# Reordering the per-group steps of the token phase on the tensor and vector engines

A Trainium2 kernel in raw Bass, reviewed for correctness before it was run.

## The reference

~~~python
import numpy as np
import jax
import jax.numpy as jnp
def _softmax(x, axis=-1):
    return jax.nn.softmax(x, axis=axis)
def _gelu(x):
    return jax.nn.gelu(x, approximate=True)
def _silu(x):
    return jax.nn.silu(x)
def _sigmoid(x):
    return jax.nn.sigmoid(x)
def _layernorm(x, axis=-1, eps=1e-05):
    m = jnp.mean(x, axis=axis, keepdims=True)
    v = jnp.var(x, axis=axis, keepdims=True)
    return (x - m) / jnp.sqrt(v + eps)
def _scatter_add(tgt, idx, src, axis=0):
    return tgt.at[idx].add(src)
def _segment_sum(src, seg, n):
    return jax.ops.segment_sum(src, seg, n)
kernel_name = 'mk_vit_tower_d1_tok_img512_r4_a7b2cb'
def setup_inputs(seed: int=0):
    np.random.seed(seed)
    _w = jnp.asarray
    def _rec_inputs():
        import jax
        import jax.numpy as jnp
        _rk = jax.random.key(seed)
        x = -0.000190493 + 0.999948 * jax.random.normal(jax.random.fold_in(_rk, 1), (64, 2, 104, 104), jnp.float32)
        return x
    x = _rec_inputs()
    def _L0_tok_setup():
        import jax, jax.numpy as jnp
        import numpy as np
        HP = 4
        PATCH = 8
        EPS = 1e-07
        def _shifts(x):
            h, w = (x.shape[2], x.shape[3])
            pad2 = ((0, 0), (0, 0))
            left_up = jnp.pad(x[:, :, HP:, :w - HP], pad2 + ((0, HP), (HP, 0)))
            right_up = jnp.pad(x[:, :, HP:, HP:], pad2 + ((0, HP), (0, HP)))
            left_down = jnp.pad(x[:, :, :h - HP, :w - HP], pad2 + ((HP, 0), (HP, 0)))
            right_down = jnp.pad(x[:, :, :h - HP, HP:], pad2 + ((HP, 0), (0, HP)))
            return (left_up, right_up, left_down, right_down)
        key = jax.random.key(seed)
        k1, k2, k3, k4 = jax.random.split(key, 4)
        B, C, S = (128, 2, 104)
        embed_dim = 128
        x = jax.random.normal(k1, (B, C, S, S), dtype=jnp.float32)
        gamma = 1.0 + 0.05 * jax.random.normal(k2, (10, S, S), dtype=jnp.float32)
        beta = 0.05 * jax.random.normal(k3, (10, S, S), dtype=jnp.float32)
        W = 0.02 * jax.random.normal(k4, (embed_dim, 10, PATCH, PATCH), dtype=jnp.float32)
        b = jnp.zeros((embed_dim,), dtype=jnp.float32)
        return {'x': x, 'gamma': gamma, 'beta': beta, 'W': W, 'b': b}
    _L0_tok_all = _L0_tok_setup()
    _L0_tok_in = {k: v for k, v in _L0_tok_all.items() if k in ('gamma', 'beta', 'W', 'b')}
    del _L0_tok_all
    def _L0_attn_setup():
        import jax, jax.numpy as jnp
        import numpy as np
        B, S, D = (2, 512, 128)
        H = 8
        G = 4
        LAMBDA_INIT = 0.2
        EPS = 1e-05
        key = jax.random.key(seed)
        ks = jax.random.split(key, 16)
        n = jax.random.normal
        return {'x': n(ks[0], (B, S, D), jnp.float32), 'K1_w': n(ks[1], (D, D), jnp.float32) * 0.02, 'K1_b': n(ks[2], (D,), jnp.float32) * 0.02, 'Q1_w': n(ks[3], (D, D), jnp.float32) * 0.02, 'K2_w': n(ks[4], (D, D), jnp.float32) * 0.02, 'K2_b': n(ks[5], (D,), jnp.float32) * 0.02, 'Q2_w': n(ks[6], (D, D), jnp.float32) * 0.02, 'V_w': n(ks[7], (D, D), jnp.float32) * 0.02, 'lambda_q1': n(ks[8], (H, 1), jnp.float32), 'lambda_k1': n(ks[9], (H, 1), jnp.float32), 'lambda_q2': n(ks[10], (H, 1), jnp.float32), 'lambda_k2': n(ks[11], (H, 1), jnp.float32), 'gn_w': jnp.ones((D,), jnp.float32), 'gn_b': jnp.zeros((D,), jnp.float32), 'out_w': n(ks[12], (D, D), jnp.float32) * 0.02, 'out_b': n(ks[13], (D,), jnp.float32) * 0.02}
    _L0_attn_all = _L0_attn_setup()
    _L0_attn_in = {k: v for k, v in _L0_attn_all.items() if k in ('K1_w', 'K1_b', 'Q1_w', 'K2_w', 'K2_b', 'Q2_w', 'V_w', 'lambda_q1', 'lambda_k1', 'lambda_q2', 'lambda_k2', 'gn_w', 'gn_b', 'out_w', 'out_b')}
    del _L0_attn_all
    def _L0_ffn_setup():
        import jax, jax.numpy as jnp
        import numpy as np
        K = 2
        key = jax.random.key(seed)
        k1, k2, k3, k4 = jax.random.split(key, 4)
        B, L, D, H, E = (8, 256, 128, 256, 16)
        x = jax.random.normal(k1, (B, L, D), dtype=jnp.float32)
        W_gate = jax.random.normal(k2, (D, E), dtype=jnp.float32) * 0.02
        W1 = jax.random.normal(k3, (E, D, H), dtype=jnp.float32) * 0.02
        W2 = jax.random.normal(k4, (E, H, D), dtype=jnp.float32) * 0.02
        return {'x': x, 'W_gate': W_gate, 'W1': W1, 'W2': W2}
    _L0_ffn_all = _L0_ffn_setup()
    _L0_ffn_in = {k: v for k, v in _L0_ffn_all.items() if k in ('W_gate', 'W1', 'W2')}
    del _L0_ffn_all
    return {'x': x, 'L0_tok_gamma': _L0_tok_in['gamma'], 'L0_tok_beta': _L0_tok_in['beta'], 'L0_tok_W': _L0_tok_in['W'], 'L0_tok_b': _L0_tok_in['b'], 'L0_attn_K1_w': _L0_attn_in['K1_w'], 'L0_attn_K1_b': _L0_attn_in['K1_b'], 'L0_attn_Q1_w': _L0_attn_in['Q1_w'], 'L0_attn_K2_w': _L0_attn_in['K2_w'], 'L0_attn_K2_b': _L0_attn_in['K2_b'], 'L0_attn_Q2_w': _L0_attn_in['Q2_w'], 'L0_attn_V_w': _L0_attn_in['V_w'], 'L0_attn_lambda_q1': _L0_attn_in['lambda_q1'], 'L0_attn_lambda_k1': _L0_attn_in['lambda_k1'], 'L0_attn_lambda_q2': _L0_attn_in['lambda_q2'], 'L0_attn_lambda_k2': _L0_attn_in['lambda_k2'], 'L0_attn_gn_w': _L0_attn_in['gn_w'], 'L0_attn_gn_b': _L0_attn_in['gn_b'], 'L0_attn_out_w': _L0_attn_in['out_w'], 'L0_attn_out_b': _L0_attn_in['out_b'], 'L0_ffn_W_gate': _L0_ffn_in['W_gate'], 'L0_ffn_W1': _L0_ffn_in['W1'], 'L0_ffn_W2': _L0_ffn_in['W2']}
def reference(x, L0_tok_gamma, L0_tok_beta, L0_tok_W, L0_tok_b, L0_attn_K1_w, L0_attn_K1_b, L0_attn_Q1_w, L0_attn_K2_w, L0_attn_K2_b, L0_attn_Q2_w, L0_attn_V_w, L0_attn_lambda_q1, L0_attn_lambda_k1, L0_attn_lambda_q2, L0_attn_lambda_k2, L0_attn_gn_w, L0_attn_gn_b, L0_attn_out_w, L0_attn_out_b, L0_ffn_W_gate, L0_ffn_W1, L0_ffn_W2):
    import jax
    import jax.numpy as jnp
    def _L0_tok_ref(x, gamma, beta, W, b):
        import jax, jax.numpy as jnp
        import numpy as np
        HP = 4
        PATCH = 8
        EPS = 1e-07
        def _shifts(x):
            h, w = (x.shape[2], x.shape[3])
            pad2 = ((0, 0), (0, 0))
            left_up = jnp.pad(x[:, :, HP:, :w - HP], pad2 + ((0, HP), (HP, 0)))
            right_up = jnp.pad(x[:, :, HP:, HP:], pad2 + ((0, HP), (0, HP)))
            left_down = jnp.pad(x[:, :, :h - HP, :w - HP], pad2 + ((HP, 0), (HP, 0)))
            right_down = jnp.pad(x[:, :, :h - HP, HP:], pad2 + ((HP, 0), (0, HP)))
            return (left_up, right_up, left_down, right_down)
        lu, ru, ld, rd = _shifts(x)
        concat = jnp.concatenate((x, lu, ru, ld, rd), axis=1)
        mean = jnp.mean(concat, axis=(1, 2, 3), keepdims=True)
        var = jnp.var(concat, axis=(1, 2, 3), keepdims=True)
        normed = (concat - mean) * jax.lax.rsqrt(var + EPS)
        normed = normed * gamma[None] + beta[None]
        y = jax.lax.conv_general_dilated(normed, W, window_strides=(PATCH, PATCH), padding='VALID', dimension_numbers=('NCHW', 'OIHW', 'NCHW'))
        y = y + b[None, :, None, None]
        B, E = (y.shape[0], y.shape[1])
        y = y.reshape(B, E, -1).transpose(0, 2, 1)
        return y
    def _L0_attn_ref(x, K1_w, K1_b, Q1_w, K2_w, K2_b, Q2_w, V_w, lambda_q1, lambda_k1, lambda_q2, lambda_k2, gn_w, gn_b, out_w, out_b):
        import jax, jax.numpy as jnp
        import numpy as np
        B, S, D = (2, 512, 128)
        H = 8
        G = 4
        LAMBDA_INIT = 0.2
        EPS = 1e-05
        b, s, d = x.shape
        hd = d // H
        def heads(t):
            return t.reshape(b, s, H, hd).transpose(0, 2, 1, 3)
        q1 = heads(x @ Q1_w.T)
        k1 = heads(x @ K1_w.T + K1_b)
        q2 = heads(x @ Q2_w.T)
        k2 = heads(x @ K2_w.T + K2_b)
        v = heads(x @ V_w.T)
        scale = hd ** 0.5
        a1 = jax.nn.softmax(jnp.einsum('bhqd,bhkd->bhqk', q1, k1) / scale, axis=-1)
        a2 = jax.nn.softmax(jnp.einsum('bhqd,bhkd->bhqk', q2, k2) / scale, axis=-1)
        lam = jnp.exp(lambda_q1 * lambda_k1) - jnp.exp(lambda_q2 * lambda_k2) + LAMBDA_INIT
        attn = a1 - lam.reshape(1, H, 1, 1) * a2
        o = jnp.einsum('bhqk,bhkd->bhqd', attn, v)
        o = o.transpose(0, 2, 1, 3).reshape(b, s, d)
        xc = o.transpose(0, 2, 1).reshape(b, G, d // G, s)
        mu = xc.mean(axis=(2, 3), keepdims=True)
        var = xc.var(axis=(2, 3), keepdims=True)
        xn = ((xc - mu) * jax.lax.rsqrt(var + EPS)).reshape(b, d, s)
        xn = xn * gn_w[None, :, None] + gn_b[None, :, None]
        y = xn.transpose(0, 2, 1) @ out_w.T + out_b
        return y
    def _L0_ffn_ref(x, W_gate, W1, W2):
        import jax, jax.numpy as jnp
        import numpy as np
        K = 2
        B, L, D = x.shape
        E = W_gate.shape[1]
        xf = x.reshape(-1, D)
        T = xf.shape[0]
        probs = jax.nn.softmax(xf @ W_gate, axis=-1)
        top_g, top_i = jax.lax.top_k(probs, K)
        gates = jnp.zeros((T, E), dtype=x.dtype).at[jnp.arange(T)[:, None], top_i].set(top_g)
        def step(y, params):
            W1e, W2e, ge = params
            h = jax.nn.gelu(xf @ W1e, approximate=False)
            return (y + ge[:, None] * (h @ W2e), None)
        y0 = jnp.zeros((T, D), dtype=x.dtype)
        y, _ = jax.lax.scan(step, y0, (W1, W2, gates.T))
        return y.reshape(B, L, D)
    h = _L0_tok_ref(x, L0_tok_gamma, L0_tok_beta, L0_tok_W, L0_tok_b)
    h = h + _L0_attn_ref(_layernorm(h, axis=-1), L0_attn_K1_w, L0_attn_K1_b, L0_attn_Q1_w, L0_attn_K2_w, L0_attn_K2_b, L0_attn_Q2_w, L0_attn_V_w, L0_attn_lambda_q1, L0_attn_lambda_k1, L0_attn_lambda_q2, L0_attn_lambda_k2, L0_attn_gn_w, L0_attn_gn_b, L0_attn_out_w, L0_attn_out_b)
    h = h + _L0_ffn_ref(_layernorm(h, axis=-1), L0_ffn_W_gate, L0_ffn_W1, L0_ffn_W2)
    return h
_drawn_inputs = setup_inputs
def setup_inputs(seed=0):
    import zlib
    import numpy as np
    out = dict(_drawn_inputs(seed))
    spreads = {'L0_tok_b': (0.0, 0.1), 'L0_attn_gn_w': (1.0, 0.2), 'L0_attn_gn_b': (0.0, 0.1)}
    factors = {'L0_attn_K1_w': 3.548,
     'L0_attn_K1_b': 8.0,
     'L0_attn_Q1_w': 3.614,
     'L0_attn_K2_w': 4.668,
     'L0_attn_K2_b': 8.0,
     'L0_attn_Q2_w': 4.569,
     'L0_ffn_W_gate': 7.171,
     'L0_ffn_W1': 6.777,
     'L0_ffn_W2': 6.561}
    for name, (base, spread) in spreads.items():
        noise = np.random.default_rng([zlib.crc32(name.encode()), seed]).standard_normal(out[name].shape)
        drawn = base * np.exp(spread * noise) if base else spread * noise
        out[name] = jnp.asarray(drawn.astype(out[name].dtype))
    for name, factor in factors.items():
        out[name] = (out[name] * factor).astype(out[name].dtype)
    return out
~~~

## The kernel before

This version passed the check below.

Parts that the change does not touch are left out, as marked.

~~~python
import concourse.bass as bass
from concourse import mybir
from concourse.bass import ds
from contextlib import ExitStack
F32 = mybir.dt.float32
BF16 = mybir.dt.bfloat16
U32 = mybir.dt.uint32
I32 = mybir.dt.int32
ALU = mybir.AluOpType
ACT = mybir.ActivationFunctionType
AX = mybir.AxisListType
B, C, S = 64, 2, 104
PATCH, HALF = 8, 4
NP = S // PATCH
NT = NP * NP
ND = NP + 1
V = 5
D = 128
GB = 8
NG = B // GB
GT = GB * NT
TT = 104
TPG = GT // TT
NTILES = NG * TPG
TOKENS = B * NT
IMG = PATCH * S
DPAD = IMG + S + IMG + HALF
# ... lines 28 to 48 left out
        body(b, b // 2, b % 2)
    with eng.Fori(first // 2, (n - last) // 2) as i:
        body(2 * i, i, 0)
        body(2 * i + 1, i, 1)
    for b in range(n - last, n):
        body(b, b // 2, b % 2)
def sb_of(nc, ctx, prefix):
    return lambda name, shape, dt=F32: ctx.enter_context(nc.sbuf_tensor(f"{prefix}_{name}", shape, dt))
def ps_of(nc, ctx, prefix):
    return lambda name, shape, dt=F32: ctx.enter_context(nc.psum_tensor(f"{prefix}_{name}", shape, dt))
def sem_of(nc, ctx, prefix):
    return lambda name: ctx.enter_context(nc.semaphore(f"{prefix}_{name}"))
def token_phase(nc, x, gamma, beta, tok_w, tok_b, edge_masks, ident, hid, xt):
    ctx = ExitStack()
    with ctx:
        sb, ps, sem = sb_of(nc, ctx, "t"), ps_of(nc, ctx, "t"), sem_of(nc, ctx, "t")
        raw_p = [sb(f"raw_p{u}", [GB * NP, C, IMG]) for u in range(2)]
        raw_d = [sb(f"raw_d{u}", [GB * ND, DPAD + S]) for u in range(2)]
        cols_p = sb("cols_p", [GB * NP, NP, C, PATCH, PATCH])
        cols_d = sb("cols_d", [GB * ND, ND, C, PATCH, PATCH])
        pat = [sb(f"pat{u}", [128, GB, NP, NP]) for u in range(2)]
        dia = [sb(f"dia{u}", [128, GB, ND, ND]) for u in range(2)]
        norm = sb("norm", [128, V, GB, NT])
        gam = sb("gam", [128, V, NT])
        bet = xt[:, 0:V * NT].rearrange("p (v n) -> p v n", v=V)
        w = sb("w", [128, V, D])
        bias = sb("bias", [TT, D])
        bias13 = sb("bias13", [TT, TPG, D])
        masks = sb("masks", [128, 2])
        ones = sb("ones", [128, 128])
        half = sb("half", [128, TPG])
        st = sb("st", [128, GB, V, 6])
        mv = sb("mv", [128, GB, 2])
        mm = sb("mm", [128, GB])
        ms = sb("ms", [128, GB, 2])
        var = sb("var", [128, GB])
        rstd = sb("rstd", [128, GB])
        shift = sb("shift", [128, GB])
        tst = sb("tst", [TT, TPG, 6])
        tmv = sb("tmv", [TT, TPG, 2])
        tvar = sb("tvar", [TT, TPG])
        trstd = sb("trstd", [TT, TPG])
        xl = [sb(f"xl{u}", [TT, 4, D]) for u in range(2)]
        tp = [ps(f"tp{i}", [128, 4, 128]) for i in range(4)]
        stp = ps("stp", [128, 512])
        yp = [ps(f"yp{i}", [128, 512]) for i in range(2)]
        xp = ps("xp", [128, 4, TT])
        s_const = sem("const")
        s_in = [sem("in0"), sem("in1")]
        s_init = sem("init")
        s_cols = sem("cols")
        s_tp = sem("tp")
        s_tpe = sem("tpe")
        s_stat = sem("stat")
        s_statp = sem("statp")
        s_var = sem("var")
        s_rstd = sem("rstd")
        s_shift = sem("shift")
        s_norm = sem("norm")
        s_gam = sem("gam")
        s_bet = sem("bet")
        s_rep = sem("rep")
        s_bt = sem("bt")
        s_bias = sem("bias")
        s_yp = sem("yp")
        s_y = sem("y")
        s_tvar = sem("tvar")
        s_trstd = sem("trstd")
        s_xl = sem("xl")
        s_xp = sem("xp")
        s_xpe = sem("xpe")
        s_ts = sem("ts")
        s_tmv = sem("tmv")
        s_pix = sem("pix")
        FILLS = 8
        XFILLS = 4
        PIX_LINKS = 6
        block = ctx.enter_context(nc.Block())
        @block.sync
        def _(sp):
            sp.dma_start(gam[:, :, :], gamma).then_inc(s_const, 16)
            sp.dma_start(bet[:, :, :], beta).then_inc(s_const, 16)
            sp.dma_start(w[:, :, :], tok_w).then_inc(s_const, 16)
            sp.dma_start(bias[:, :], tok_b).then_inc(s_const, 16)
            sp.dma_start(masks[:, :], edge_masks).then_inc(s_const, 16)
            sp.dma_start(ident[0][:, :], ident[1]).then_inc(s_const, 16)
            def load(g, i, u):
                if isinstance(g, int) and g < 2:
                    sp.wait_ge(s_init, 1)
                wait_count(sp, s_cols, 2, g - 2, 2)
                img = x[ds(g * GB, GB)] if not isinstance(g, int) else x[g * GB:(g + 1) * GB]
                for c in range(C):
                    sp.dma_start(raw_p[u][:, c, :], img[:, c].rearrange("b (p i) w -> b p (i w)", i=PATCH))\
                        .then_inc(s_in[u], 16)
                    o = HALF + c * IMG
                    sp.dma_start(raw_d[u][GB:GB * NP, o:o + IMG],
                                 img[:, c, HALF:S - HALF].rearrange("b (p i) w -> p b (i w)", i=PATCH))\
                        .then_inc(s_in[u], 16)
                    o = HALF + c * IMG
                    h = HALF * S
                    sp.dma_start(raw_d[u][0:GB, o + h:o + 2 * h],
                                 img[:, c, 0:HALF].rearrange("b i w -> b (i w)")).then_inc(s_in[u], 16)
                    sp.dma_start(raw_d[u][GB * NP:GB * ND, o:o + h],
                                 img[:, c, S - HALF:S].rearrange("b i w -> b (i w)")).then_inc(s_in[u], 16)
            rounds(sp, NG, 2, 0, load)
        LOADS = 16 * C * 4
        @block.gpsimd
        def _(pool):
            pool.memset(ones[:, :], 1.0 / 128.0)
            pool.memset(half[:, :], -0.5)
            pool.memset(raw_d[0][:, :], 0.0)
            pool.memset(raw_d[1][:, :], 0.0).then_inc(s_init, 1)
            pool.wait_ge(s_const, 96)
            def order(g, i, u):
                wait_value(pool, s_in[u], LOADS * (i + 1), s_const)
                wait_count(pool, s_tp, FILLS, g - 1, 4, met=s_const)
                for c in range(C):
                    ins = pool.tensor_copy(cols_p[:, :, c, :, :],
                                           raw_p[u][:, c, :].rearrange("p (i q j) -> p q i j", i=PATCH, j=PATCH))
                ins.then_inc(s_cols, 1)
                wait_count(pool, s_tp, FILLS, g - 1, FILLS, met=s_const)
                for c in range(C):
                    o = c * IMG
                    pool.tensor_copy(cols_d[:, 0:NP, c, :, :],
                                     raw_d[u][:, o:o + IMG].rearrange("p (i q j) -> p q i j", i=PATCH, j=PATCH))
                    o += S
                    ins = pool.tensor_copy(cols_d[:, NP, c, :, :],
                                           raw_d[u][:, o:o + IMG].rearrange("p (i w) -> p i w", w=S)[:, :, 0:PATCH])
                ins.then_inc(s_cols, 1)
            def image_power(g):
                wait_count(pool, s_var, 1, g, 1)
                wait_count(pool, s_norm, GB, g - 1, GB)
                pool.tensor_tensor(rstd[:, :], var[:, :], half[:, 0:GB], ALU.pow).then_inc(s_rstd, 1)
            def token_power(g):
                wait_count(pool, s_tvar, 1, g, 1)
                pool.tensor_tensor(trstd[:, :], tvar[:, :], half[0:TT, :], ALU.pow).then_inc(s_trstd, 1)
            def body(g, i, u):
                left = NG if not isinstance(g, int) else NG - g
                if left > 2:
                    order(g + 2, i + 1, u)
                if left > 1:
                    image_power(g + 1)
                token_power(g)
            order(0, 0, 0)
            order(1, 0, 1)
            image_power(0)
            rounds(pool, NG, 2, 2, body)
        def fills():
            for k in range(4):
                yield "p", 4 * k, min(4, NP - 4 * k)
            for k in range(4):
                yield "d", 4 * k, min(4, ND - 4 * k)
        @block.tensor
        def _(pe):
            pe.wait_ge(s_const, 96)
            pe.wait_ge(s_init, 1)
            def turn(g):
                for f, (kind, q0, n) in enumerate(fills()):
                    if f in (0, 4):
                        wait_count(pe, s_cols, 2, g, 1 + f // 4)
                    wait_count(pe, s_tpe, FILLS, g, f - 3)
                    cols, rows = (cols_p, GB * NP) if kind == "p" else (cols_d, GB * ND)
                    for q in range(n):
                        ins = pe.transpose(tp[f % 4][:, q, 0:rows],
                                           cols[:, q0 + q, :, :, :].rearrange("p c i j -> p (c i j)"),
                                           ident[0][0:rows, 0:rows])
                    ins.then_inc(s_tp, 1)
            def stats(g):
                wait_count(pe, s_stat, 1, g, 1)
                pe.matmul(stp[:, 0:2 * GB], ones[:, :], mv[:, :, :].rearrange("p b k -> p (b k)"),
                          start=True, stop=True).then_inc(s_statp, 1)
            def embed(g):
                for k in range(XFILLS):
                    wait_count(pe, s_y, XFILLS, g, k - 1)
                    for t in range(4 * k, min(4 * k + 4, TPG)):
                        wait_count(pe, s_gam, GB, g, -(-TT * (t + 1) // NT))
                        for v in range(V):
                            ins = pe.matmul(yp[k % 2][0:TT, (t - 4 * k) * D:(t - 4 * k + 1) * D],
                                            norm[:, v, :, :].rearrange("p b n -> p (b n)")[:, t * TT:(t + 1) * TT],
                                            w[:, v, :], start=v == 0, stop=v == V - 1)
                    ins.then_inc(s_yp, 1)
            def turn_normed(g):
                for k in range(XFILLS):
                    wait_count(pe, s_xl, XFILLS, g, k + 1)
                    wait_count(pe, s_xpe, XFILLS, g, k)
                    for t in range(4 * k, min(4 * k + 4, TPG)):
                        ins = pe.transpose(xp[:, t - 4 * k, :], xl[k % 2][:, t - 4 * k, :], ident[0][0:TT, 0:TT])
                    ins.then_inc(s_xp, 1)
            def body(g, i, u):
                left = NG if not isinstance(g, int) else NG - g
                if left > 1:
                    stats(g + 1)
                embed(g)
                if left > 2:
                    turn(g + 2)
                turn_normed(g)
            for v in range(V):
                ins = pe.matmul(yp[0][:, 0:NT], w[:, v, :], bet[:, v, :], start=v == 0, stop=v == V - 1)
            ins.then_inc(s_bet, 1)
            pe.wait_ge(s_rep, 1)
            for t in range(TPG):
                ins = pe.transpose(tp[t // 4][0:TT, t % 4, :],
                                   norm[:, 0, :, :].rearrange("p b n -> p (b n)")[:, t * TT:(t + 1) * TT],
                                   ident[0][:, :])
            ins.then_inc(s_bt, 1)
            pe.wait_ge(s_bias, 1)
            turn(0)
            turn(1)
            stats(0)
            rounds(pe, NG, 2, 2, body)
        @block.scalar
        def _(act):
            act.wait_ge(s_const, 96)
            def evict(g, u):
                wait_count(act, s_gam, GB, g - 2, GB)
                for f, (kind, q0, n) in enumerate(fills()):
                    wait_count(act, s_tp, FILLS, g, f + 1)
                    src = tp[f % 4]
                    if kind == "p":
                        ins = act.activation(pat[u][:, :, :, q0:q0 + n].rearrange("p b a q -> p q (b a)"),
                                             src[:, 0:n, 0:GB * NP], ACT.Copy)
                    else:
                        out = dia[u][:, :, :, :].rearrange("p b a q -> p q a b")
                        src = src[:, :, 0:GB * ND].rearrange("p q (a b) -> p q a b", b=GB)
                        lo, hi = q0, q0 + n
                        if lo == 0:
                            act.activation(out[:, 0], src[:, 0], ACT.Copy, scale=masks[:, 0:1])
                            lo = 1
                        if hi == ND:
                            act.activation(out[:, NP], src[:, NP - q0], ACT.Copy, scale=masks[:, 1:2])
                            hi = NP
                        ins = act.activation(out[:, lo:hi], src[:, lo - q0:hi - q0], ACT.Copy)
                    ins.then_inc(s_tpe, 1)
            def normalise(g, u):
                wait_count(act, s_shift, 1, g, 1)
                for b in range(GB):
                    for buf in (pat[u], dia[u]):
                        ins = act.activation(buf[:, b, :, :], buf[:, b, :, :], ACT.Identity,
                                             bias=shift[:, b:b + 1], scale=rstd[:, b:b + 1])
                    ins.then_inc(s_norm, 1)
            def body(g, i, u):
                normalise(g, u)
                if not (isinstance(g, int) and g + 2 >= NG):
                    evict(g + 2, u)
                for k in range(XFILLS):
                    wait_count(act, s_xp, XFILLS, g, k + 1)
                    n = min(4, TPG - 4 * k)
                    act.activation(xt[:, ds(g * GT + 4 * k * TT, n * TT)].rearrange("p (t n) -> p t n", n=TT),
                                   xp[:, 0:n, :], ACT.Copy).then_inc(s_xpe, 1)
            evict(0, 0)
            evict(1, 1)
            rounds(act, NG, 2, 2, body)
        @block.vector
        def _(dve):
            dve.wait_ge(s_const, 96)
            def pixel_stats(g, u, link):
                wait_count(dve, s_tpe, FILLS, g, FILLS, met=s_const)
                for b in range(GB):
                    dve.bn_stats(st[:, b, 0, :], pat[u][:, b, :, :].rearrange("p a q -> p (a q)"))
                    for v, (r, c) in enumerate(((1, 0), (1, 1), (0, 0), (0, 1))):
                        ins = dve.bn_stats(st[:, b, v + 1, :], dia[u][:, b, r:r + NP, c:c + NP])
                link(ins, met=s_const)
                for b in range(GB):
                    ins = dve.bn_aggr(mv[:, b, :], st[:, b, :, :].rearrange("p v k -> p (v k)"))
                link(ins)
                link(dve.tensor_tensor(mm[:, :], mv[:, :, 0], mv[:, :, 0], ALU.mult))
                dve.tensor_tensor(mv[:, :, 1], mv[:, :, 1], mm[:, :], ALU.add).then_inc(s_stat, 1)
            def pixel_var(g, link):
                wait_count(dve, s_statp, 1, g, 1)
                link(dve.tensor_copy(ms[:, :, :].rearrange("p b k -> p (b k)"), stp[:, 0:2 * GB]))
                link(dve.tensor_tensor(mm[:, :], ms[:, :, 0], ms[:, :, 0], ALU.mult))
                link(dve.tensor_tensor(mm[:, :], ms[:, :, 1], mm[:, :], ALU.subtract))
                dve.tensor_scalar(var[:, :], mm[:, :], 0.0, 1e-7, ALU.max, ALU.add).then_inc(s_var, 1)
            def pixel_shift(g):
                wait_count(dve, s_rstd, 1, g, 1)
                dve.scalar_tensor_tensor(out=shift[:, :], in0=ms[:, :, 0], scalar=-1.0, in1=rstd[:, :],
                                         op0=ALU.mult, op1=ALU.mult).then_inc(s_shift, 1)
            def times_gamma(g, u):
                wait_count(dve, s_yp, XFILLS, g - 1, XFILLS)
                for b in range(GB):
                    wait_count(dve, s_norm, GB, g, b + 1)
                    out = norm[:, :, b, :].rearrange("p v (a q) -> p v a q", q=NP)
                    gm = gam[:, :, :].rearrange("p v (a q) -> p v a q", q=NP)
                    dve.tensor_tensor(out[:, 0], pat[u][:, b, :, :], gm[:, 0], ALU.mult)
                    for v, (r, c) in enumerate(((1, 0), (1, 1), (0, 0), (0, 1))):
                        ins = dve.tensor_tensor(out[:, v + 1], dia[u][:, b, r:r + NP, c:c + NP], gm[:, v + 1], ALU.mult)
                    ins.then_inc(s_gam, 1)
            def put(g):
                for k in range(XFILLS + 2):
                    if k < XFILLS:
                        n = min(4, TPG - 4 * k)
                        wait_count(dve, s_yp, XFILLS, g, k + 1)
                        dve.tensor_tensor(hid[:, ds(g * TPG + 4 * k, n), :],
                                          yp[k % 2][0:TT, 0:n * D].rearrange("p (t d) -> p t d", d=D),
                                          bias13[:, 4 * k:4 * k + n, :], ALU.add).then_inc(s_y, 1)
                    if 0 < k <= XFILLS:
                        wait_count(dve, s_y, XFILLS, g, k, met=s_const)
                        for t in range(4 * (k - 1), min(4 * k, TPG)):
                            row = hid[:, ds(g * TPG + t, 1), :].rearrange("p o d -> p (o d)")
                            ins = dve.bn_stats(tst[:, t, :], row)
                        ins.then_inc(s_ts, 1)
                    if 1 < k:
                        wait_count(dve, s_ts, XFILLS, g, k - 1, met=s_const)
                        for t in range(4 * (k - 2), min(4 * (k - 1), TPG)):
                            ins = dve.bn_aggr(tmv[:, t, :], tst[:, t, :])
                ins.then_inc(s_tmv, 1)
                wait_count(dve, s_tmv, 1, g, 1)
                dve.tensor_scalar(tvar[:, :], tmv[:, :, 1], 1e-5, None, ALU.add).then_inc(s_tvar, 1)
            def normalise(g):
                wait_count(dve, s_trstd, 1, g, 1)
                for t in range(TPG):
                    if t % 4 == 0:
                        wait_count(dve, s_xp, XFILLS, g, t // 4 - 1)
                    row = hid[:, ds(g * TPG + t, 1), :].rearrange("p o d -> p (o d)")
                    ins = dve.tensor_scalar(xl[t // 4 % 2][:, t % 4, :], row, tmv[:, t, 0:1], trstd[:, t:t + 1],
                                            ALU.subtract, ALU.mult)
                    if t % 4 == 3 or t == TPG - 1:
                        ins.then_inc(s_xl, 1)
            def body(g, i, u):
                more = not (isinstance(g, int) and g + 1 >= NG)
                pix = Chain(dve, s_pix, PIX_LINKS, g + 1)
                if more:
                    pixel_stats(g + 1, 1 - u, pix.link)
                times_gamma(g, u)
                if more:
                    pixel_var(g + 1, pix.link)
                    pix.end()
                put(g)
                if more:
                    pixel_shift(g + 1)
                normalise(g)
            dve.wait_ge(s_bet, 1)
            dve.tensor_copy(norm[:, 0, :, :], yp[0][:, 0:NT].unsqueeze(1).broadcast_to([128, GB, NT])).then_inc(s_rep, 1)
            dve.wait_ge(s_bt, 1)
            for k in range(XFILLS):
                n = min(4, TPG - 4 * k)
                ins = dve.tensor_tensor(bias13[:, 4 * k:4 * k + n, :], tp[k][0:TT, 0:n, :],
                                        bias[:, :].unsqueeze(1).broadcast_to([TT, n, D]), ALU.add)
            ins.then_inc(s_bias, 1)
            dve.wait_ge(s_bias, 1)
            pix = Chain(dve, s_pix, PIX_LINKS, 0)
            pixel_stats(0, 0, pix.link)
            pixel_var(0, pix.link)
            pixel_shift(0)
            rounds(dve, NG, 2, 2, body)
H = 8
HD = D // H
HP = H // 2
A = 2
KA, KB = 128, NT - 128
KBP = 64
ODD = KA + KBP
TAILS = ((0, 2, 4), (1, 3, 5), (6, 7))
SLOTS = H + len(TAILS)
UNIT = 3
STEPS = -(-SLOTS // UNIT)
FLIPS = -(-SLOTS // 2)
PVS = HP + 1
def slots_of(j):
    return range(UNIT * j, min(UNIT * j + UNIT, SLOTS))
def attention_phase(nc, proj_w, k_bias, head_mask, lam_in, ident, xt):
    ctx = ExitStack()
    with ctx:
        sb, ps, sem = sb_of(nc, ctx, "a"), ps_of(nc, ctx, "a"), sem_of(nc, ctx, "a")
        w = sb("w", [128, 5, D])
        kbias = sb("kbias", [128, A])
        hmask = sb("hmask", [128, H])
        lam4 = sb("lam4", [128, 4, SLOTS])
        lw = sb("lw", [128, 2, SLOTS])
        nlam = sb("nlam", [128, SLOTS])
        xc = [sb(f"xc{u}", [128, KA + KBP]) for u in range(2)]
        qf = [sb(f"qf{u}", [128, A, NT]) for u in range(2)]
        kf = [sb(f"kf{u}", [128, A, KB + NT]) for u in range(2)]
        qm = [sb(f"qm{u}", [128, A, SLOTS, 128]) for u in range(2)]
        nmax = sb("nmax", [128, A, SLOTS])
        rsum = sb("rsum", [128, A, SLOTS])
        rcp = sb("rcp", [128, A, SLOTS])
        prob = sb("prob", [128, STEPS, A, UNIT, NT])
        att = sb("att", [128, FLIPS, ODD + NT])
        flip = sb("flip", [128, FLIPS, 3, 128])
        va = [sb(f"va{u}", [128, HP, 2, 2 * HD]) for u in range(2)]
        vb = [sb(f"vb{u}", [128, HP, 2 * HD]) for u in range(2)]
        vc = [sb(f"vc{u}", [128, 96]) for u in range(2)]
        bx = ps("bx", [128, 512])
        bs = [ps(f"bs{i}", [128, 512]) for i in range(4)]
        bt = [ps(f"bt{i}", [128, 512]) for i in range(2)]
        bo = ps("bo", [128, 512])
        s_const = sem("const")
        s_zero = sem("zero")
        s_lam = sem("lam")
        s_xc = sem("xc")
        s_q, s_qe = sem("q"), sem("qe")
        s_k, s_ke = sem("k"), sem("ke")
        s_kt = sem("kt")
        s_v, s_ve = sem("v"), sem("ve")
        s_qm = sem("qm")
        s_s = sem("s")
        s_mx = sem("mx")
        s_p = sem("p")
        s_comb = sem("comb")
        s_t, s_te = sem("t"), sem("te")
        s_pv = sem("pv")
        s_o = sem("o")
        s_dve = sem("dve")
        UNITS = A * STEPS
        LINKS = 3 * STEPS
        block = ctx.enter_context(nc.Block())
        @block.sync
        def _(sp):
            for dst, src in ((w[:, :, :], proj_w), (kbias[:, :], k_bias), (hmask[:, :], head_mask),
                             (lam4[:, :, :], lam_in)):
                sp.dma_start(dst, src).then_inc(s_const, 16)
        CONST = 16 * 4
        @block.gpsimd
        def _(pool):
            for u in range(2):
                for t in (xc[u][:, NT:], qm[u][:, :, H:, :], va[u][:, :, :, :], vb[u][:, :, :], vc[u][:, :]):
                    pool.memset(t, 0.0)
            ins = pool.memset(att[:, :, :], 0.0)
            ins.then_inc(s_zero, 1)
            pool.wait_ge(s_zero, 1)
            pool.wait_ge(s_const, CONST)
            def fetch(b, u):
                wait_count(pool, s_v, 1, b - 2, 1, met=s_const)
                pool.tensor_copy(xc[u][:, 0:NT], xt[:, ds(b * NT, NT)]).then_inc(s_xc, 1)
            def spread(b, u):
                wait_count(pool, s_qe, 1, b, 1)
                wait_count(pool, s_s, UNITS, b - 2, UNITS)
                for a in range(A):
                    pool.tensor_tensor(qm[u][:, a, 0:H, :], qf[u][:, a, 0:KA].unsqueeze(1).broadcast_to([128, H, KA]),
                                       hmask[:, :].unsqueeze(2).broadcast_to([128, H, KA]), ALU.mult)
                    for i, heads in enumerate(TAILS):
                        n, hs = len(heads), slice(heads[0], heads[-1] + 1, heads[1] - heads[0])
                        ins = pool.tensor_tensor(
                            qm[u][:, a, H + i, 0:n * KB].rearrange("p (h n) -> p h n", n=KB),
                            qf[u][:, a, KA:NT].unsqueeze(1).broadcast_to([128, n, KB]),
                            hmask[:, hs].unsqueeze(2).broadcast_to([128, n, KB]), ALU.mult)
                ins.then_inc(s_qm, 1)
            def wrap(b, u):
                wait_count(pool, s_ke, 1, b, 1, met=s_const)
                pool.tensor_copy(kf[u][:, :, 0:KB], kf[u][:, :, NT:]).then_inc(s_kt, 1)
            def body(b, i, u):
                if not (isinstance(b, int) and b + 2 >= B):
                    fetch(b + 2, u)
                    spread(b + 2, u)
                    wrap(b + 2, u)
            for b in range(2):
                fetch(b, b)
            for b in range(2):
                spread(b, b)
                wrap(b, b)
            rounds(pool, B, 2, 2, body)
        @block.tensor
        def _(pe):
            pe.wait_ge(s_const, CONST)
            pe.wait_ge(s_zero, 1)
            def queries(b, u):
                wait_count(pe, s_xc, 1, b, 1)
                wait_count(pe, s_ve, 1, b - 1, 1)
                for a in range(A):
                    ins = pe.matmul(bx[:, a * NT:(a + 1) * NT], w[:, a, :], xc[u][:, 0:NT], start=True, stop=True)
                ins.then_inc(s_q, 1)
            def keys(b, u):
                wait_count(pe, s_qe, 1, b, 1)
                for a in range(A):
                    ins = pe.matmul(bx[:, a * NT:(a + 1) * NT], w[:, 2 + a, :], xc[u][:, 0:NT], start=True, stop=True)
                ins.then_inc(s_k, 1)
            def values(b, u):
                wait_count(pe, s_ke, 1, b, 1)
                pe.matmul(bx[:, 0:D], xc[u][:, 0:KA], w[:, 4, :], start=True, stop=True)
                pe.matmul(bx[0:KBP, D:2 * D], xc[u][:, KA:], w[:, 4, :], start=True, stop=True)
                pe.matmul(bx[KBP:, D:2 * D], xc[u][:, KA:], w[:, 4, :], start=True, stop=True).then_inc(s_v, 1)
            def score(b, u, j):
                if j == 0:
                    wait_count(pe, s_qm, 1, b, 1)
                    wait_count(pe, s_kt, 1, b, 1)
                for a in range(A):
                    n = A * j + a
                    wait_count(pe, s_p, UNITS, b, n - 3)
                    for s, t in enumerate(slots_of(j)):
                        k0 = 0 if t % 2 else KB
                        ins = pe.matmul(bs[n % 4][:, s * NT:(s + 1) * NT], qm[u][:, a, t, :], kf[u][:, a, k0:k0 + NT],
                                        start=True, stop=True)
                    ins.then_inc(s_s, 1)
            def turn(b, j):
                done = min(SLOTS, UNIT * (j + 1))
                for k in range(FLIPS):
                    if not UNIT * j < min(2 * k + 2, SLOTS) <= done:
                        continue
                    wait_count(pe, s_comb, STEPS, b, j + 1)
                    wait_count(pe, s_te, FLIPS, b, k - 1)
                    for c, col in enumerate((0, KA, ODD + KB)[:3 if 2 * k + 1 < SLOTS else 2]):
                        ins = pe.transpose(bt[k % 2][:, c * 128:(c + 1) * 128], att[:, k, col:col + 128], ident[0][:, :])
                    ins.then_inc(s_t, 1)
            def weigh(b, u, g):
                wait_count(pe, s_te, FLIPS, b, g + 1 if g < HP else FLIPS)
                if g == 0:
                    wait_count(pe, s_ve, 1, b, 1)
                    wait_count(pe, s_o, 1, b - 1, 1)
                if g < HP:
                    out = bo[32 * g:32 * g + 32, 0:KA]
                    for o in range(2):
                        pe.matmul(out, va[u][:, g, o, :], flip[:, g, 2 * o, :], start=o == 0, stop=False)
                    ins = pe.matmul(out, vb[u][:, g, :], flip[:, g, 1, :], start=False, stop=True)
                else:
                    for g in range(HP):
                        out = bo[32 * g:32 * g + 32, KA:NT]
                        for o in range(2):
                            i = next(i for i, heads in enumerate(TAILS) if 2 * g + o in heads)
                            at = KB * TAILS[i].index(2 * g + o)
                            pe.matmul(out, va[u][:, g, o, :], flip[:, HP + i // 2, 2 * (i % 2), at:at + KB],
                                      start=o == 0, stop=False)
                        if g < HP - 1:
                            ins = pe.matmul(out, vb[u][:, g, :], flip[:, HP, 1, KB * g:KB * g + KB], start=False, stop=True)
                        else:
# ... lines 564 to 674 left out
        def _(dve):
# ... lines 676 to 709 left out
            def body(b, i, u):
                more = not (isinstance(b, int) and b + 1 >= B)
                chain = Chain(dve, s_dve, LINKS, b)
                for j in range(STEPS):
                    combine(b, j, chain)
                    if j + 2 < STEPS:
                        reduce(b, j + 2)
                    elif more:
                        reduce(b + 1, j + 2 - STEPS)
                    if j == 1 and not (isinstance(b, int) and b == 0):
# ... lines 720 to 725 left out
E = 16
K = 2
F = 256
ROW = D + 1
PT = 128
CAP = TOKENS + PT
MTILES = (K * TOKENS + E * (PT - 1)) // PT
XROWS = E * CAP + PT
NOWHERE = 1 << 20
def routing_phase(nc, gn, group_mean, out_w, out_b, gate_w, iotas, prefix, w12, ident, hid, xt, gates, table,
                  weights, xd):
    ctx = ExitStack()
    with ctx:
# ... lines 739 to 823 left out
        PROJ_LINKS, GATE_LINKS = 11, 13 + TPG
        XF = 4
# ... lines 826 to 840 left out
        CONST = 160
        @block.gpsimd
        def _(pool):
# ... lines 844 to 862 left out
            def body(g, i, u):
                more = not (isinstance(g, int) and g + 1 >= NG)
                past = not (isinstance(g, int) and g == 0)
                if past:
                    send(g - 1, 1 - u, range(0, 4))
                token_power(g)
                if past:
                    send(g - 1, 1 - u, range(4, 8))
                if more:
                    image_power(g + 1)
                if past:
# ... lines 874 to 880 left out
        def _(pe):
# ... lines 882 to 915 left out
            def body(g, i, u):
                more = not (isinstance(g, int) and g + 1 >= NG)
                turn(g, u)
                logits(g)
                if more:
                    stats(g + 1)
                count(g)
                if more:
                    project(g + 1, 1 - u, range(XF))
            stats(0)
# ... lines 926 to 953 left out
        def _(dve):
# ... lines 955 to 1055 left out
            def body(g, i, u):
                more = not (isinstance(g, int) and g + 1 >= NG)
                proj, gate = Chain(dve, s_proj, PROJ_LINKS, g + 1), Chain(dve, s_gate, GATE_LINKS, g)
                if more:
                    image_stats(g + 1, proj.link)
                less_top(g, gate.link)
                if more:
                    image_var(g + 1, proj.link)
                best_two(g, gate.link)
                if more:
                    image_affine(g + 1, proj.link)
                places(g, u, gate.link)
                gate.end()
                if more:
                    residual(g + 1, proj.link)
                    normalise(g + 1, i + u, 1 - u, proj.link)
# ... lines 1072 to 1108 left out
def expert_phase(nc, weights, ident, table, xd, yd):
    ctx = ExitStack()
    with ctx:
        sb, ps, sem = sb_of(nc, ctx, "e"), ps_of(nc, ctx, "e"), sem_of(nc, ctx, "e")
        R = 8
        YR = 4
        HR = 4
# ... lines 1116 to 1238 left out
def combine_phase(nc, hid, gates, yd, out):
    ctx = ExitStack()
    with ctx:
        sb, sem = sb_of(nc, ctx, "c"), sem_of(nc, ctx, "c")
        N = 4
# ... lines 1244 to 1252 left out
        ROUNDS = NTILES // N
# ... lines 1254 to 1286 left out
def vit_tower_kernel(nc, x, gamma, beta, tok_w, tok_b, edge_masks, ident_in, proj_w, k_bias, head_mask, lam, gn, group_mean, out_w, out_b, gate_w, iota_e, region, dest, tile_no, prefix,
                     w12, out):
    xd = nc.dram_tensor("routed_rows", [XROWS, ROW], F32, kind="Internal").ap()
    yd = nc.dram_tensor("expert_rows", [K * TOKENS, D], F32, kind="Internal").ap()
# ... lines 1291 to 1305 left out
def kernel(**inputs):
# ... lines 1307 to 1349 left out
    for name, v in laid.items():
        v = _np.ascontiguousarray(v)
        arrays[f"in_{name}_dram"] = v
        args[name] = nc.dram_tensor(f"in_{name}_dram", v.shape, _mybir.dt.from_np(v.dtype), kind="ExternalInput").ap()
    args["out"] = nc.dram_tensor("out_0_dram", (B, NT, D), _mybir.dt.float32, kind="ExternalOutput").ap()
# ... lines 1355 to 1358 left out
~~~

## The change

The change moves work on the current image group ahead of the statistics for the next one. The vector engine multiplies group g by gamma before it takes pixel statistics of group g+1. The tensor engine starts the patch embedding of group g before the cross-partition averaging matmul of group g+1. The aim is to give the embedding its operands earlier in each trip and to keep the next group's statistics together as one block.

~~~diff
--- before.py
+++ after.py
@@ -235,11 +235,11 @@
                         ins = pe.transpose(xp[:, t - 4 * k, :], xl[k % 2][:, t - 4 * k, :], ident[0][0:TT, 0:TT])
                     ins.then_inc(s_xp, 1)
             def body(g, i, u):
                 left = NG if not isinstance(g, int) else NG - g
+                embed(g)
                 if left > 1:
                     stats(g + 1)
-                embed(g)
                 if left > 2:
                     turn(g + 2)
                 turn_normed(g)
             for v in range(V):
@@ -366,12 +366,11 @@
                         ins.then_inc(s_xl, 1)
             def body(g, i, u):
                 more = not (isinstance(g, int) and g + 1 >= NG)
                 pix = Chain(dve, s_pix, PIX_LINKS, g + 1)
+                times_gamma(g, u)
                 if more:
                     pixel_stats(g + 1, 1 - u, pix.link)
-                times_gamma(g, u)
-                if more:
                     pixel_var(g + 1, pix.link)
                     pix.end()
                 put(g)
                 if more:
~~~

## The check

The check is the build for the chip, then a run in the instruction-level simulator with its race detector on. The run must end, and the outputs must be finite and agree with the reference within bounds. The ways it can end:

A. it passes
B. a data race: two accesses to the same memory (SBUF, PSUM or DRAM) that nothing orders, a PSUM bank conflict among them
C. a semaphore race: a wait that different increments can meet, or an increment or clear that is not ordered with a wait and can change what the wait sees
D. deadlock or hang: instructions wait on each other for ever, whether the build finds the cycle, the simulator stops, or the run times out
E. NaN or inf turns up in an output or on the way
F. wrong values: finite, but they differ from the reference by more than the check allows
G. a read of memory that was never written or still holds another tile's data, or an access out of bounds
H. the build refuses the kernel: no space, an operand or instruction that the hardware rules do not allow, or a check of the builder such as low-precision accumulation
I. the chip stops the program with an error

## The review, before the run

Only the order of calls changes in the two `body` functions of the token phase. No wait, increment, shape or buffer changes. The main risk is therefore a new cycle between in-order engine streams, followed by an ordering that the old sequence supplied without an explicit wait.

**PE against DVE through `s_y` and `s_statp` (least trust).**
- TPG is 8·169/104 = 13, so `embed(g)` has four fills of 4, 4, 4 and 1 tiles over two banks, `yp[k % 2]`.
- Each fill first does `wait_count(pe, s_y, XFILLS, g, k - 1)`. The targets are 4g−1, 4g, 4g+1 and 4g+2.
- For g = 0, fills 0 and 1 pass at once. Fill 2 needs `s_y` ≥ 1.
- `s_y` is incremented only in `put(g)`, by the add that evacuates `yp`.
- On DVE the new order is `times_gamma(0)`, `pixel_stats(1)`, `pixel_var(1)`, `put(0)`.
- `pixel_var(1)` opens with `wait_count(dve, s_statp, 1, g, 1)`, which for group 1 means `s_statp` ≥ 2.
- The preamble's `stats(0)` gives 1. The second increment comes from `stats(1)`, which PE now issues after all of `embed(0)`.

This closes a cycle. PE stands in `embed(0)` fill 2 waiting for `put(0)`. `put(0)` stands behind `pixel_var(1)` in the DVE stream. `pixel_var(1)` waits for `stats(1)`, which stands behind `embed(0)` in the PE stream.

Two `yp` banks let PE run only two fills ahead, and the embedding has four. The old PE order ran `stats(g+1)` first, so `s_statp` was already on its way before `embed` could block. The DVE move alone would also have cycled with the old PE order only if `stats(1)` needed something after `embed`, and it does not. The PE move is what breaks it.

**Other engines cannot release the cycle.**
- ACT finishes `normalise(0)`, then `evict(2)` waits for `s_tp` from `turn(2)`, which is behind `embed(0)`.
- Pool can run `order(2)`, then `image_power(1)` waits for `s_var` = 2 from `pixel_var(1)`.
- Nothing else increments `s_y` or `s_statp`.
- `rounds(..., 2, 2, body)` runs the first trips with Python integers, so this occurs at g = 0, before the hardware loop.

**Checked and found safe up to that point.**
- `norm`: the preamble transposes that read it are covered by `dve.wait_ge(s_bt, 1)`. Later rewrites wait on `s_yp` for g−1, and PE reads wait on `s_gam`.
- `pat` and `dia`: `times_gamma(0)` waits for each `s_norm`, and `pixel_stats(1)` reads the other pair after `s_tpe` ≥ 16. ACT's `evict(g+2)` still waits for all eight `s_gam`.
- `st`, `mv`, `mm`: the `pix` chain still has three links in `pixel_stats` and three in `pixel_var`, which matches `PIX_LINKS = 6`. `mv` is rewritten only after the previous `s_statp` wait.
- `stp` and `yp` are separate PSUM tensors. The preamble's use of `yp[0]` is finished before `s_rep` and `s_bias`, so embed fills 0 and 1 add no bank conflict.
- `rstd` and `shift`: `image_power(1)` cannot run early, because `s_var` is still 1.
- Shapes, dtypes, numerics and the other phases are untouched.

No race or bad read appears in the part that executes before the cycle. The run should therefore stop with all engines waiting, in the first group.

Chances: A 2%, B 1%, C 1%, D 94%, E 0.5%, F 0.5%, G 0.5%, H 0.5%, I 0%.

Forecast: D

## The result

The version deadlocked.

~~~text
DeadlockException: Deadlock detected!
simulate(): machine quiescent with 29 timeline(s) still parked — deadlock:
  core 0 I-10613: parked on SemWait { wait: SyncWait { sync_type: semaphore, id: 104, ant_name: Some("t_cols"), wait_mode: sem_ge_reg, wait_value: None, wait_reg: Some("SP_tmp_128") }, receive_overhead_ns: 0 }
  core 0 I-1356: parked on SemWait { wait: SyncWait { sync_type: semaphore, id: 105, ant_name: Some("t_tp"), wait_mode: sem_ge_imm, wait_value: Some(17), wait_reg: None }, receive_overhead_ns: 8 }
  core 0 I-1358: parked on DeviceAcquire { device: Engine { engine: Activation, component: WAIT_STAGE }, role: OTHER, parts: DeviceParts { mask: 65535, mode: 0 } }
  core 0 I-1360: parked on DeviceAcquire { device: Engine { engine: Activation, component: WAIT_STAGE }, role: OTHER, parts: DeviceParts { mask: 65535, mode: 0 } }
  core 0 I-1362: parked on DeviceAcquire { device: Engine { engine: Activation, component: WAIT_STAGE }, role: OTHER, parts: DeviceParts { mask: 65535, mode: 0 } }
  core 0 I-1364: parked on DeviceAcquire { device: Engine { engine: Activation, component: WAIT_STAGE }, role: OTHER, parts: DeviceParts { mask: 65535, mode: 0 } }
  core 0 I-1365: parked on DeviceAcquire { device: Engine { engine: Activation, component: WAIT_STAGE }, role: OTHER, parts: DeviceParts { mask: 65535, mode: 0 } }
  core 0 I-1367: parked on DeviceAcquire { device: Engine { engine: Activation, component: WAIT_STAGE }, role: OTHER, parts: DeviceParts { mask: 65535, mode: 0 } }
  core 0 I-1369: parked on DeviceAcquire { device: Engine { engine: Activation, component: WAIT_STAGE }, role: OTHER, parts: DeviceParts { mask: 65535, mode: 0 } }
  core 0 I-1371: parked on DeviceAcquire { device: Engine { engine: Activation, component: WAIT_STAGE }, role: OTHER, parts: DeviceParts { mask: 65535, mode: 0 } }
  core 0 I-1378: parked on DeviceAcquire { device: Engine { engine: Activation, component: ISSUE_QUEUE }, role: OTHER, parts: DeviceParts { mask: 65535, mode: 0 } }
  core 0 I-1868: parked on SemWait { wait: SyncWait { sync_type: semaphore, id: 108, ant_name: Some("t_statp"), wait_mode: sem_ge_imm, wait_value: Some(2), wait_reg: None }, receive_overhead_ns: 7 }
  core 0 I-1870: parked on DeviceAcquire { device: Engine { engine: DVE, component: WAIT_STAGE }, role: OTHER, parts: DeviceParts { mask: 65535, mode: 0 } }
  core 0 I-1872: parked on DeviceAcquire { device: Engine { engine: DVE, component: WAIT_STAGE }, role: OTHER, parts: DeviceParts { mask: 65535, mode: 0 } 
~~~

## The repair

A later version passed the same check. Against the failing version:

~~~diff
--- before.py
+++ after.py
@@ -295,24 +295,26 @@
                     n = min(4, TPG - 4 * k)
                     act.activation(xt[:, ds(g * GT + 4 * k * TT, n * TT)].rearrange("p (t n) -> p t n", n=TT),
                                    xp[:, 0:n, :], ACT.Copy).then_inc(s_xpe, 1)
             evict(0, 0)
             evict(1, 1)
             rounds(act, NG, 2, 2, body)
         @block.vector
         def _(dve):
             dve.wait_ge(s_const, 96)
-            def pixel_stats(g, u, link):
+            def pixel_stats(g, u, images):
                 wait_count(dve, s_tpe, FILLS, g, FILLS, met=s_const)
-                for b in range(GB):
+                for b in images:
                     dve.bn_stats(st[:, b, 0, :], pat[u][:, b, :, :].rearrange("p a q -> p (a q)"))
                     for v, (r, c) in enumerate(((1, 0), (1, 1), (0, 0), (0, 1))):
                         ins = dve.bn_stats(st[:, b, v + 1, :], dia[u][:, b, r:r + NP, c:c + NP])
+                return ins
+            def pixel_sums(ins, link):
                 link(ins, met=s_const)
                 for b in range(GB):
                     ins = dve.bn_aggr(mv[:, b, :], st[:, b, :, :].rearrange("p v k -> p (v k)"))
                 link(ins)
                 link(dve.tensor_tensor(mm[:, :], mv[:, :, 0], mv[:, :, 0], ALU.mult))
                 dve.tensor_tensor(mv[:, :, 1], mv[:, :, 1], mm[:, :], ALU.add).then_inc(s_stat, 1)
             def pixel_var(g, link):
                 wait_count(dve, s_statp, 1, g, 1)
                 link(dve.tensor_copy(ms[:, :, :].rearrange("p b k -> p (b k)"), stp[:, 0:2 * GB]))
@@ -327,72 +329,79 @@
                 wait_count(dve, s_yp, XFILLS, g - 1, XFILLS)
                 for b in range(GB):
                     wait_count(dve, s_norm, GB, g, b + 1)
                     out = norm[:, :, b, :].rearrange("p v (a q) -> p v a q", q=NP)
                     gm = gam[:, :, :].rearrange("p v (a q) -> p v a q", q=NP)
                     dve.tensor_tensor(out[:, 0], pat[u][:, b, :, :], gm[:, 0], ALU.mult)
                     for v, (r, c) in enumerate(((1, 0), (1, 1), (0, 0), (0, 1))):
                         ins = dve.tensor_tensor(out[:, v + 1], dia[u][:, b, r:r + NP, c:c + NP], gm[:, v + 1], ALU.mult)
                     ins.then_inc(s_gam, 1)
-            def put(g):
-                for k in range(XFILLS + 2):
-                    if k < XFILLS:
-                        n = min(4, TPG - 4 * k)
-                        wait_count(dve, s_yp, XFILLS, g, k + 1)
-                        dve.tensor_tensor(hid[:, ds(g * TPG + 4 * k, n), :],
-                                          yp[k % 2][0:TT, 0:n * D].rearrange("p (t d) -> p t d", d=D),
-                                          bias13[:, 4 * k:4 * k + n, :], ALU.add).then_inc(s_y, 1)
-                    if 0 < k <= XFILLS:
-                        wait_count(dve, s_y, XFILLS, g, k, met=s_const)
-                        for t in range(4 * (k - 1), min(4 * k, TPG)):
-                            row = hid[:, ds(g * TPG + t, 1), :].rearrange("p o d -> p (o d)")
-                            ins = dve.bn_stats(tst[:, t, :], row)
-                        ins.then_inc(s_ts, 1)
-                    if 1 < k:
-                        wait_count(dve, s_ts, XFILLS, g, k - 1, met=s_const)
-                        for t in range(4 * (k - 2), min(4 * (k - 1), TPG)):
-                            ins = dve.bn_aggr(tmv[:, t, :], tst[:, t, :])
-                ins.then_inc(s_tmv, 1)
-                wait_count(dve, s_tmv, 1, g, 1)
-                dve.tensor_scalar(tvar[:, :], tmv[:, :, 1], 1e-5, None, ALU.add).then_inc(s_tvar, 1)
+            def put(g, k):
+                if k < XFILLS:
+                    n = min(4, TPG - 4 * k)
+                    wait_count(dve, s_yp, XFILLS, g, k + 1)
+                    dve.tensor_tensor(hid[:, ds(g * TPG + 4 * k, n), :],
+                                      yp[k % 2][0:TT, 0:n * D].rearrange("p (t d) -> p t d", d=D),
+                                      bias13[:, 4 * k:4 * k + n, :], ALU.add).then_inc(s_y, 1)
+                if 0 < k <= XFILLS:
+                    wait_count(dve, s_y, XFILLS, g, k, met=s_const)
+                    for t in range(4 * (k - 1), min(4 * k, TPG)):
+                        row = hid[:, ds(g * TPG + t, 1), :].rearrange("p o d -> p (o d)")
+                        ins = dve.bn_stats(tst[:, t, :], row)
+                    ins.then_inc(s_ts, 1)
+                if 1 < k:
+                    wait_count(dve, s_ts, XFILLS, g, k - 1, met=s_const)
+                    for t in range(4 * (k - 2), min(4 * (k - 1), TPG)):
+                        ins = dve.bn_aggr(tmv[:, t, :], tst[:, t, :])
+                if k == XFILLS + 1:
+                    ins.then_inc(s_tmv, 1)
+                    wait_count(dve, s_tmv, 1, g, 1)
+                    dve.tensor_scalar(tvar[:, :], tmv[:, :, 1], 1e-5, None, ALU.add).then_inc(s_tvar, 1)
             def normalise(g):
                 wait_count(dve, s_trstd, 1, g, 1)
                 for t in range(TPG):
                     if t % 4 == 0:
                         wait_count(dve, s_xp, XFILLS, g, t // 4 - 1)
                     row = hid[:, ds(g * TPG + t, 1), :].rearrange("p o d -> p (o d)")
                     ins = dve.tensor_scalar(xl[t // 4 % 2][:, t % 4, :], row, tmv[:, t, 0:1], trstd[:, t:t + 1],
                                             ALU.subtract, ALU.mult)
                     if t % 4 == 3 or t == TPG - 1:
                         ins.then_inc(s_xl, 1)
             def body(g, i, u):
                 more = not (isinstance(g, int) and g + 1 >= NG)
                 pix = Chain(dve, s_pix, PIX_LINKS, g + 1)
                 times_gamma(g, u)
+                put(g, 0)
                 if more:
-                    pixel_stats(g + 1, 1 - u, pix.link)
+                    pixel_stats(g + 1, 1 - u, range(GB // 2))
+                put(g, 1)
+                if more:
+                    pixel_sums(pixel_stats(g + 1, 1 - u, range(GB // 2, GB)), pix.link)
+                put(g, 2)
+                if more:
                     pixel_var(g + 1, pix.link)
                     pix.end()
-                put(g)
+                for k in range(3, XFILLS + 2):
+                    put(g, k)
                 if more:
                     pixel_shift(g + 1)
                 normalise(g)
             dve.wait_ge(s_bet, 1)
             dve.tensor_copy(norm[:, 0, :, :], yp[0][:, 0:NT].unsqueeze(1).broadcast_to([128, GB, NT])).then_inc(s_rep, 1)
             dve.wait_ge(s_bt, 1)
             for k in range(XFILLS):
                 n = min(4, TPG - 4 * k)
                 ins = dve.tensor_tensor(bias13[:, 4 * k:4 * k + n, :], tp[k][0:TT, 0:n, :],
                                         bias[:, :].unsqueeze(1).broadcast_to([TT, n, D]), ALU.add)
             ins.then_inc(s_bias, 1)
             dve.wait_ge(s_bias, 1)
             pix = Chain(dve, s_pix, PIX_LINKS, 0)
-            pixel_stats(0, 0, pix.link)
+            pixel_sums(pixel_stats(0, 0, range(GB)), pix.link)
             pixel_var(0, pix.link)
             pixel_shift(0)
             rounds(dve, NG, 2, 2, body)
 H = 8
 HD = D // H
 HP = H // 2
 A = 2
 KA, KB = 128, NT - 128
 KBP = 64
~~~

## Which parts matter

Each of these was run through the same check:

- only the part of the repair at lines 310 to 310 (from `link(ins, met=s_const)`) of the failing version: was refused by the build ("AssertionError: (3, 6) /   line 394, in _: rounds(dve, NG, 2, 2, body) /   line 49, in rounds: body(b, b // 2, b % 2)")
- the repair without its part at lines 304 to 306 (from `def pixel_stats(g, u, link):`) of the failing version: failed with a data race ("RaceCondition: Single-core race (core 0) / WRITE(t_st) without proper synchronization with prior op WRITE(t_st) which is DVE instruction #102, but this WRITE is only synchronized with DVE instructions through #101. / Prior Instruction I-1816 : DVE BNStats wait:S[t_tpe]>=16 out=[dt.float32@t_st_set:[[240, 128], [1, 6]]] in=[dt.float32@t_pat1_set:[[1352, 128], [1, 169]]] ")

## Why

**The fault.** Two in-order streams each hold the other's release behind a wait.

Tensor engine, code order in trip 0 of the failing version: `embed(g)`, then `stats(g + 1)`. TPG is 8·169/104 = 13, so the embedding has four fills (4, 4, 4 and 1 tiles) over two banks, `yp[k % 2]`. Each fill starts with `wait_count(pe, s_y, XFILLS, g, k - 1)`. For g = 0 the targets are −1, 0, 1 and 2, so fill 2 needs `s_y` ≥ 1 and fill 3 needs `s_y` ≥ 2.

Vector engine, code order in the same trip: `times_gamma(g, u)`, `pixel_stats(g + 1, ...)`, `pixel_var(g + 1, ...)`, then `put(g)`. `pixel_var(1)` opens with `wait_count(dve, s_statp, 1, g, 1)`, so it needs 2. Only `put` increments `s_y`.

The preamble's `stats(0)` gave `s_statp` = 1. The second increment is in `stats(1)`, later in the PE stream than fill 2. The first `s_y` increment is in `put(0)`, later in the DVE stream than `pixel_var(1)`. So fill 2 waits for `put(0)`, which stands behind a wait for `stats(1)`, which stands behind fill 2.

**The message.**
- I-1868 is parked on `t_statp` with value 2. Only `pixel_var` waits on that semaphore, and 1·1+1 = 2 makes it group 1.
- I-1356 is parked on `t_tp` with value 17. That is `evict(2)`, first fill, 8·2+1; the increment belongs to `turn(2)`, behind `embed(0)`.
- The SP wait on `t_cols` follows from Pool. `order(3)` lies behind `image_power(1)`, which needs `s_var` = 2 from `pixel_var(1)`. Its value sits in a register, so its trip is not fixed here.
- The print stops after 14 of the 29 parked timelines. No PE row on `t_y` is among them; that link comes from the code.

The PE swap is the cause. The old DVE order also had `pixel_var(g + 1)` before `put(g)`, and passed because `stats(g + 1)` came before `embed(g)`. Either swap alone: not run.

**The repair.** It leaves the PE order alone. It cuts `put(g)` into `put(g, k)` and places `put(g, 0)` and `put(g, 1)` before `pixel_var(g + 1, pix.link)`. They give `s_y` = 4g+1 and 4g+2, exactly what fills 2 and 3 need. `embed(g)` ends, and `stats(g + 1)` runs once `pixel_sums` has raised `s_stat`. No wait is loosened, so this is a cure.

`put(g, 2)` ahead of `pixel_var` is not needed for this. Nor, by reading, is splitting the statistics into two halves of the images. Whole `pixel_stats` with two puts before `pixel_var` should do (not run).

**The part runs** show only that the helper split must be taken whole.
- Line 310 alone moves three of the six links into `pixel_sums`, which nothing calls. The chain's check then reports `(3, 6)`.
- Without lines 304 to 306 the `range` argument lands in the unused `link`, and both calls write all eight images.
- DVE instructions count 5 in the bias preamble, 40 for `pixel_stats(0)`, 8+2 for the `pixel_sums` after it, 4 for `pixel_var(0)`, 1 for `pixel_shift(0)`, 40 for `times_gamma(0)` and 1 for `put(0, 0)`: 101. So #102 is the first `bn_stats` of group 1. The wait in `put(0, 1)` on `s_y` ≥ 1 covers only through #101, and the second pass rewrites `st` unordered.

Neither run isolates the reordering of `put`. That it cures the deadlock rests on the full repair's pass and the counts above.

## On a chip

It should hang on a chip too, though this was not run there: the waits and their order are in the code, and the Trainium skill's "Debugging Trainium Hangs" page lists an unsatisfiable set of semaphore waits among the causes of a kernel hang. The TensorE page adds that only weight loads are pulled ahead and matmuls stay in program order, so `stats(1)` could not overtake the blocked fill.

## The review in hindsight

The review named the cycle and the letter. The deciding step was to turn both waits into numbers and then ask where each missing increment stands in its own stream: "The second increment comes from `stats(1)`, which PE now issues after all of `embed(0)`", set beside "`put(0)` stands behind `pixel_var(1)` in the DVE stream". The count that made it certain was four fills against two `yp` banks, which lets PE run only two fills ahead.

It also predicted two waits that bear on the tool's rows: `s_statp` ≥ 2 on DVE, printed as such, and `evict(2)` waiting for `s_tp` from `turn(2)`, printed as 17. Its claim that the PE move is the cause agrees with the code before the change, where DVE already had `pixel_var` ahead of `put`. No run separates the two swaps.

The walk over the other engines covers ACT and Pool but not SP, which also shows up parked. This does not weaken the argument, because SP increments neither `s_y` nor `s_statp`.

## What to carry to other kernels

When steps are reordered within an in-order engine's stream, list for each moved step which semaphore it raises and which waits now stand in front of it, then do the same for the engine that needs that increment. Count how many fills a producer can run ahead on its banks: here two banks and four fills made the embedding depend on its own evacuation, so nothing that the evacuating engine waits for ahead of the evacuations the embedding needs may sit behind the embedding. Here, splitting the consumer so that it frees enough banks before its blocking wait kept the new tensor-engine order without loosening any wait.
